# A change to a kernel

A Trainium2 kernel in Tile for eight cores. Each change is traced through the code before it is run; then its result is given, and at the end why.

## The inputs

From the reference program:

~~~python
kernel_name = 'mk_adj_resnorm_d1_adj_r2_fb7ef5'
~~~

The reference program's inputs, by name, type and shape, before any split over the cores:

~~~text
x: bfloat16 [128, 128, 384]
adj: bfloat16 [128, 128, 128]
L0_gnn_Wl: bfloat16 [2, 384, 384]
L0_gnn_bl: bfloat16 [2, 384]
L0_gnn_Ws: bfloat16 [2, 384, 384]
L0_gnn_bs: bfloat16 [2, 384]
L0_gnn_Wr: bfloat16 [2, 384, 384]
L0_gnn_br: bfloat16 [2, 384]
L0_gnn_ln_w: bfloat16 [2, 384]
L0_gnn_ln_b: bfloat16 [2, 384]
~~~

## The kernel

This version passes the check below.

~~~python
import math
import concourse.bass as bass
import concourse.tile as tile
from concourse import mybir
from concourse.kernels.custom_comms.operand import get_peer_info
from concourse.libnrt import PhysicalAddress, logical_to_physical_core_id
AF = mybir.ActivationFunctionType
ALU = mybir.AluOpType
AX = mybir.AxisListType
F32 = mybir.dt.float32
BF16 = mybir.dt.bfloat16
NB = 16
G = 4
NG = NB // G
P = 128
D = 384
C = 3
L = 2
def input_shard_spec():
    return {
        "x": (("core_a", "core_b", "hbm"), None, None),
        "adj": (("core_a", "core_b", "hbm"), None, None),
    }
ORDER = [(0, 0), (1, 0), (2, 0), (0, 1), (3, 0), (1, 1), (2, 1), (3, 1)]
NU = len(ORDER)
PIECES = [(0, 0, 4), (1, 0, 2), (1, 2, 2), (2, 0, 2), (2, 2, 2), (3, 0, 2), (3, 2, 2)]
KAPPA = 2.0 ** -16
ALPHA = KAPPA / math.sqrt(D * 1e-12)
def kernel(tc, ins, outs):
    nc = tc.nc
    x, adj = ins["x"], ins["adj"]
    out = outs[0]
    inv_t = 1.0 / math.sqrt(float(D))
    inv_sqrt_d = 1.0 / math.sqrt(float(D))
    ET = mybir.EngineType
    with (
        tc.sbuf_pool(name="const", bufs=1) as const,
        tc.sbuf_pool(name="work", bufs=2) as work,
        tc.psum_pool(name="pt", bufs=2) as pt,
        tc.psum_pool(name="pu", bufs=2) as pu,
        tc.psum_pool(name="ph", bufs=2) as ph,
        tc.psum_pool(name="pc", bufs=2) as pc,
    ):
        xs = [const.tile([P, G, D], BF16, name=f"x{g}") for g in range(NG)]
        adjs = [const.tile([P, G, P], BF16, name=f"adj{g}") for g in range(NG)]
        biasr = const.tile([P, L, 3, D], BF16, name="biasr")
        gcol_b = const.tile([P, C], BF16, name="gcol_b")
        bcol_b = const.tile([P, C], BF16, name="bcol_b")
        g2 = const.tile([P, D], BF16, name="g2")
        b2 = const.tile([P, D], BF16, name="b2")
        xg = x[:, :, :].rearrange("(b g) i d -> g i b d", g=NG)
        ag = adj[:, :, :].rearrange("(b g) i j -> g i b j", g=NG)
        W = [ins["L0_gnn_W" + t] for t in "lsr"]
        Bv = [ins["L0_gnn_b" + t] for t in "lsr"]
        wraw = {}
        def big():
            return work.tile([P, G * D], BF16, name="big", bufs=6)
        def load_w(l, t, eng):
            wraw[l, t] = big()[:, :C * D].rearrange("p (c d) -> p c d", c=C)
            eng.dma_start(out=wraw[l, t], in_=W[t][l].rearrange("(c p) d -> p c d", p=P))
        def load_bias(l):
            for t in range(3):
                nc.sync.dma_start(
                    out=biasr[:, l, t, :], in_=Bv[t][l, :].unsqueeze(0).broadcast_to([P, D])
                )
        nc.sync.dma_start(out=xs[0][:, 0:2], in_=xg[0][:, 0:2])
        nc.sync.dma_start(out=xs[0][:, 2:4], in_=xg[0][:, 2:4])
        for t in (0, 2, 1):
            load_w(0, t, nc.scalar)
        nc.sync.dma_start(out=adjs[0][:], in_=ag[0])
        load_bias(0)
        nc.sync.dma_start(out=xs[1][:], in_=xg[1])
        nc.sync.dma_start(out=adjs[1][:], in_=ag[1])
        for t in (0, 2, 1):
            load_w(1, t, nc.sync)
        load_bias(1)
        nc.sync.dma_start(out=xs[2][:], in_=xg[2])
        nc.sync.dma_start(out=adjs[2][:], in_=ag[2])
        nc.sync.dma_start(out=gcol_b[:], in_=ins["L0_gnn_ln_w"][0, :].rearrange("(c p) -> p c", p=P))
        nc.sync.dma_start(out=bcol_b[:], in_=ins["L0_gnn_ln_b"][0, :].rearrange("(c p) -> p c", p=P))
        nc.sync.dma_start(out=g2[:], in_=ins["L0_gnn_ln_w"][1, :].unsqueeze(0).broadcast_to([P, D]))
        nc.sync.dma_start(out=b2[:], in_=ins["L0_gnn_ln_b"][1, :].unsqueeze(0).broadcast_to([P, D]))
        nc.sync.dma_start(out=xs[3][:], in_=xg[3])
        nc.sync.dma_start(out=adjs[3][:], in_=ag[3])
        onesb = const.tile([P, P], BF16, name="onesb")
        nc.vector.memset(onesb[:], 1.0)
        ident = const.tile([P, P], BF16, name="ident")
        nc.gpsimd.affine_select(
            out=ident[:], in_=onesb[:], compare_op=ALU.is_equal, fill=0.0,
            base=0, pattern=[[-1, P]], channel_multiplier=1,
        )
        mhalf = const.tile([P, G], F32, name="mhalf")
        nc.vector.memset(mhalf[:], -0.5)
        onef = const.tile([P, 1], F32, name="onef")
        nc.vector.memset(onef[:], 1.0)
        notfirst = const.tile([P, 1], F32, name="notfirst")
        nc.gpsimd.affine_select(
            out=notfirst[:], in_=onef[:], compare_op=ALU.is_gt, fill=0.0,
            base=0, pattern=[[0, 1]], channel_multiplier=1,
        )
        zc = const.tile([P, 2], BF16, name="zc")
        zf = const.tile([P, 2], F32, name="zf")
        nc.vector.memset(zf[:], KAPPA * 1e-10)
        nc.vector.tensor_copy(out=zc[:, 0:1], in_=zf[:, 0:1])
        nc.vector.tensor_copy(out=zf[:, 1:2], in_=zc[:, 0:1])
        nc.vector.tensor_tensor(out=zc[:, 1:2], in0=zf[:, 0:1], in1=zf[:, 1:2], op=ALU.subtract)
        H = [const.tile([P, 2, D + 1], BF16, name=f"H{k}") for k in range(4)]
        for h in H:
            nc.vector.memset(h[:, :, D:D + 1], KAPPA)
        gcol = const.tile([P, C], F32, name="gcol")
        bcol = const.tile([P, C], F32, name="bcol")
        bsum = const.tile([P, L * 3], F32, name="bsum")
        recv = [
            const.tile([P, 7, nb, D], BF16, name=f"recv{k}") for k, (_, _, nb) in enumerate(PIECES)
        ]
        def prep_bias_act(l):
            for t in range(3):
                k = l * 3 + t
                bjunk = work.tile([P, D], BF16, name="junk")
                yield nc.scalar.activation(
                    bjunk[:], biasr[:, l, t, :], AF.Identity, scale=1.0 / D, accum_out=bsum[:, k:k + 1]
                )
        def prep_bias_dve(l):
            for t in range(3):
                k = l * 3 + t
                yield nc.vector.tensor_scalar(
                    out=biasr[:, l, t, :], in0=biasr[:, l, t, :],
                    scalar1=bsum[:, k:k + 1], scalar2=ALPHA, op0=ALU.subtract, op1=ALU.mult,
                )
            yield nc.vector.tensor_copy(out=biasr[0:1, l, 0, :], in_=biasr[0:1, l, 1, :])
        wT = [[const.tile([P, C, D], BF16, name=f"wT{l}_{t}") for t in range(3)] for l in range(L)]
        def prep_w(l, t, c):
            ps = pt.tile([P, 8 * P], BF16, name="tr")[:, :D]
            wsum = work.tile([P, 1], F32, name="wsum", bufs=4)
            wtmp = work.tile([P, D], BF16, name="wtmp", bufs=4)
            def pe():
                for ec in range(C):
                    nc.tensor.transpose(
                        ps[:, ec * P:(ec + 1) * P], wraw[l, t][:, ec, c * P:(c + 1) * P], ident[:]
                    )
            def act():
                nc.scalar.activation(wtmp[:], ps, AF.Identity, accum_out=wsum[:])
            def dve():
                nc.vector.tensor_scalar(
                    out=wsum[:], in0=wsum[:], scalar1=1.0 / D, scalar2=None, op0=ALU.mult
                )
                nc.vector.tensor_scalar(
                    out=wT[l][t][:, c, :], in0=wtmp[:], scalar1=wsum[:], scalar2=ALPHA,
                    op0=ALU.subtract, op1=ALU.mult,
                )
            return pe, act, dve
        adj3 = [const.tile([P, G, 3, P], BF16, name=f"adj3_{g}") for g in range(NG)]
        nts = {}
        class Front:
            def __init__(self, u):
                self.g, self.l = ORDER[u]
            def transposes(self):
                g, l = self.g, self.l
                src = xs[g][:] if l == 0 else nts[g]
                self.tA = pt.tile([P, 8 * P], BF16, name="tr")[:].rearrange("p (k i) -> p k i", k=8)
                for c in range(2):
                    for b in range(G):
                        nc.tensor.transpose(
                            self.tA[:, c * G + b, :], src[:, b, c * P:(c + 1) * P], ident[:]
                        )
                self.tB = pt.tile([P, 8 * P], BF16, name="tr")[:].rearrange("p (k i) -> p k i", k=8)
                for b in range(G):
                    nc.tensor.transpose(self.tB[:, b, :], src[:, b, 2 * P:3 * P], ident[:])
                if l == 0:
                    for b in range(G):
                        nc.tensor.transpose(self.tB[:, G + b, :], adjs[g][:, b, :], ident[:])
            def evacuate(self):
                g, l = self.g, self.l
                self.hT = work.tile([P, C, G, P], BF16, name="hT")
                if l == 0:
                    nc.scalar.copy(self.hT[:, 0:2].rearrange("p c b i -> p (c b) i"), self.tA)
                    nc.scalar.copy(self.hT[:, 2], self.tB[:, :G])
                    at = work.tile([P, G, P], BF16, name="adjT")
                    nc.scalar.copy(at[:], self.tB[:, G:])
                    for t, (op, cm) in enumerate(
                        [(ALU.is_gt, 1), (ALU.is_equal, 1), (ALU.is_gt, -1)]
                    ):
                        nc.gpsimd.affine_select(
                            out=adj3[g][:, :, t, :], in_=at[:], compare_op=op, fill=0.0, base=0,
                            pattern=[[0, G], [-cm, P]], channel_multiplier=cm,
                        )
                else:
                    for c in range(C):
                        ps = self.tA[:, c * G:(c + 1) * G] if c < 2 else self.tB[:, :G]
                        nc.scalar.activation(
                            self.hT[:, c], ps, AF.Relu, scale=gcol[:, c:c + 1], bias=bcol[:, c:c + 1]
                        )
            def scores(self):
                self.u = pu.tile([P, G, P], F32, name="u")
                for b in range(G):
                    for c in range(C):
                        nc.tensor.matmul(
                            self.u[:, b, :], lhsT=self.hT[:, c, b, :], rhs=self.hT[:, c, b, :],
                            start=(b == 0 and c == 0), stop=(c == C - 1), skip_group_check=True,
                        )
            def rowmax(self):
                negm = work.tile([P, G], F32, name="negm")
                nc.vector.tensor_reduce(
                    out=negm[:], in_=self.u[:], axis=AX.X, op=ALU.max, negate=True
                )
                self.dm = work.tile([P, G, P], BF16, name="dm")
                nc.vector.tensor_tensor(
                    out=self.dm[:], in0=ident[:].unsqueeze(1).broadcast_to([P, G, P]),
                    in1=negm[:].unsqueeze(2).broadcast_to([P, G, P]), op=ALU.mult,
                )
            def submax(self):
                nc.tensor.matmul(
                    self.u[:], lhsT=onesb[:], rhs=self.dm[:], start=False, stop=True,
                    skip_group_check=True,
                )
            def exp(self):
                self.et = work.tile([P, G, P], BF16, name="et")
                nc.scalar.activation(self.et[:], self.u[:], AF.Exp, scale=inv_t)
            def mask(self):
                self.dl = work.tile([P, G, 3, P], BF16, name="dl")
                nc.vector.tensor_tensor(
                    out=self.dl[:], in0=self.et[:].unsqueeze(2).broadcast_to([P, G, 3, P]),
                    in1=adj3[self.g][:], op=ALU.mult,
                )
            def diag(self):
                self.dg = pu.tile([P, G, P], F32, name="u")
                nc.tensor.matmul(
                    self.dg[:], lhsT=onesb[:], rhs=self.dl[:, :, 1, :], start=True, stop=True
                )
            def diag_sb(self):
                self.db = work.tile([P, G, P], BF16, name="db")
                nc.scalar.copy(self.db[:], self.dg[:])
            def own_state(self):
                self.hs = work.tile([P, C, G, P], BF16, name="hs")
                nc.vector.tensor_tensor(
                    out=self.hs[:], in0=self.hT[:],
                    in1=self.db[:].unsqueeze(1).broadcast_to([P, C, G, P]), op=ALU.mult,
                )
                nc.vector.tensor_copy(out=self.dl[0:1, :, 0, :], in_=self.db[0:1, :, :])
        fronts = {}
        hps, cps, sss, rr, t2s, ys, sums, sqs = {}, {}, {}, {}, {}, {}, {}, {}
        def unit(s):
            return s // G, s % G, ORDER[s // G][0], ORDER[s // G][1]
        def states(s):
            u, b, g, l = unit(s)
            f = fronts[u]
            for e, t in enumerate((0, 2)):
                hp = ph.tile([P, D], F32, name="hp")
                for c in range(C):
                    nc.tensor.matmul(
                        hp[:], lhsT=f.hT[:, c, b, :], rhs=wT[l][t][:, c, :],
                        start=(c == 0), stop=(c == C - 1),
                    )
                hps[s, e] = hp
        def states_sb(s):
            u, b, g, l = unit(s)
            h = H[s % len(H)]
            nc.vector.scalar_tensor_tensor(
                out=h[:, 0, :D], in0=hps.pop((s, 0))[:], scalar=notfirst[:], in1=biasr[:, l, 0, :],
                op0=ALU.mult, op1=ALU.add,
            )
            nc.vector.tensor_tensor(
                out=h[:, 1, :D], in0=hps.pop((s, 1))[:], in1=biasr[:, l, 2, :], op=ALU.add
            )
        def context(s):
            u, b, g, l = unit(s)
            f, h = fronts[u], H[s % len(H)]
            cp = cps[s] = pc.tile([P, D + 1], F32, name="cp")
            for c in range(C):
                nc.tensor.matmul(
                    cp[:, :D], lhsT=f.hs[:, c, b, :], rhs=wT[l][1][:, c, :],
                    start=(c == 0), stop=False, skip_group_check=True,
                )
            for e, t in enumerate((0, 2)):
                nc.tensor.matmul(
                    cp[:], lhsT=f.dl[:, b, t, :], rhs=h[:, e, :], start=False, stop=False,
                    skip_group_check=True,
                )
            for k in range(2):
                nc.tensor.matmul(
                    cp[:, D:D + 1], lhsT=f.et[:, b, :], rhs=zc[:, k:k + 1], start=False, stop=(k == 1),
                    skip_group_check=True,
                )
        def square(s):
            ss = work.tile([P, 1], F32, name="ss", bufs=4)
            junk = work.tile([P, D + 1], BF16, name="junk1")
            nc.scalar.activation(junk[:], cps[s][:], AF.Square, scale=inv_sqrt_d, accum_out=ss[:])
            r = rr[s] = work.tile([P, 1], F32, name="r", bufs=4)
            nc.gpsimd.tensor_tensor(out=r[:], in0=ss[:], in1=mhalf[:, 0:1], op=ALU.pow)
        def normed1(s):
            u, b, g, l = unit(s)
            if b == 0:
                nts[g] = big()[:].rearrange("p (b d) -> p b d", b=G)
            nc.scalar.activation(
                nts[g][:, b, :], cps.pop(s)[:, :D], AF.Identity, scale=rr.pop(s)[:]
            )
        def normed2(s):
            t0 = work.tile([P, D], BF16, name="t0")
            nc.scalar.activation(t0[:], cps.pop(s)[:, :D], AF.Identity, scale=rr.pop(s)[:])
            t1 = work.tile([P, D], BF16, name="t1")
            nc.gpsimd.tensor_tensor(out=t1[:], in0=t0[:], in1=g2[:], op=ALU.mult)
            t2 = t2s[s] = work.tile([P, D], BF16, name="t2", bufs=3)
            nc.gpsimd.tensor_tensor(out=t2[:], in0=t1[:], in1=b2[:], op=ALU.add)
        def normed2_dve(s):
            t1 = work.tile([P, D], BF16, name="t1")
            nc.vector.scalar_tensor_tensor(
                out=t1[:], in0=cps.pop(s)[:, :D], scalar=rr.pop(s)[:], in1=g2[:],
                op0=ALU.mult, op1=ALU.mult,
            )
            t2 = t2s[s] = work.tile([P, D], BF16, name="t2", bufs=3)
            nc.vector.tensor_tensor(out=t2[:], in0=t1[:], in1=b2[:], op=ALU.add)
        def residual(s):
            u, b, g, l = unit(s)
            if b == 0:
                ys[g] = big()[:].rearrange("p (b d) -> p b d", b=G)
                sums[g] = work.tile([P, G], F32, name="sums")
                sqs[g] = work.tile([P, G], F32, name="sqs")
            nc.vector.scalar_tensor_tensor(
                out=ys[g][:, b, :], in0=t2s.pop(s)[:], scalar=0.0, in1=xs[g][:, b, :],
                op0=ALU.max, op1=ALU.add, accum_out=sums[g][:, b:b + 1],
            )
        def residual_sq(s):
            u, b, g, l = unit(s)
            junk = work.tile([P, D], BF16, name="junk")
            nc.scalar.activation(
                junk[:], ys[g][:, b, :], AF.Square, scale=inv_sqrt_d, accum_out=sqs[g][:, b:b + 1]
            )
        stat = {}
        def stats(k):
            g, b0, nb = PIECES[k]
            sm, sq = sums[g][:, b0:b0 + nb], sqs[g][:, b0:b0 + nb]
            mu = work.tile([P, G], F32, name="mu")[:, :nb]
            v = work.tile([P, G], F32, name="v")[:, :nb]
            rs = work.tile([P, G], F32, name="rs")[:, :nb]
            nc.vector.scalar_tensor_tensor(
                out=v, in0=sm, scalar=-1.0 / (D * D), in1=sm, op0=ALU.mult, op1=ALU.mult
            )
            nc.vector.tensor_tensor(out=v, in0=v, in1=sq, op=ALU.add)
            nc.vector.tensor_scalar(
                out=v, in0=v, scalar1=0.0, scalar2=1e-5, op0=ALU.max, op1=ALU.add
            )
            nc.gpsimd.tensor_tensor(out=rs, in0=v, in1=mhalf[:, :nb], op=ALU.pow)
            nc.vector.tensor_scalar(out=mu, in0=sm, scalar1=1.0 / D, scalar2=None, op0=ALU.mult)
            stat[k] = mu, rs
        def result(k):
            g, b0, nb = PIECES[k]
            mu, rs = stat.pop(k)
            for j in range(nb):
                nc.vector.tensor_scalar(
                    out=xs[g][:, b0 + j, :], in0=ys[g][:, b0 + j, :],
                    scalar1=mu[:, j:j + 1], scalar2=rs[:, j:j + 1],
                    op0=ALU.subtract, op1=ALU.mult,
                )
        o_cols = out[:, :, :].rearrange("(r b g) p f -> g b p r f", r=8, g=NG)
        o_rows = out[:, :, :].rearrange("(k g) p f -> g p k f", g=NG)
        def exchange(cc, k):
            g, b0, nb = PIECES[k]
            nc.sync.dma_start(out=o_rows[g][:, b0:b0 + nb], in_=xs[g][:, b0:b0 + nb])
            for arm in tc.SwitchCoreId([ET.Pool, ET.SP], n=128):
                base = arm.logical - arm.logical % 8
                me = arm.logical % 8
                pa = [
                    PhysicalAddress.from_phys(
                        logical_to_physical_core_id(base + r, arm.node_id_4), node_id=arm.node_id_4
                    )
                    for r in range(8)
                ]
                peers = [get_peer_info(p, pa[0]) for p in pa]
                if me == 0:
                    n = sum(bin(q.peer_dma_mask).count("1") for q in peers[1:])
                    got = recv[k][:]
                    cc.wait_inc(cc.sems[k], n, acquire=[got])
                    if nb == G:
                        nc.sync.dma_start(
                            out=o_rows[g][:, G:], in_=got.rearrange("p r b f -> p (r b) f")
                        )
                    else:
                        for b in range(nb):
                            nc.sync.dma_start(out=o_cols[g][b0 + b][:, 1:], in_=got[:, :, b, :])
                else:
                    q = peers[me]
                    cc.remote_dma(
                        recv[k][:, me - 1], xs[g][:, b0:b0 + nb], remote_sem=cc.sems[k],
                        pid=q.peer_pid, routing_id=q.peer_routing_id,
                        dma_engine_mask=q.peer_dma_mask,
                    )
        NS = NU * G
        plan = {}
        def at(s, phase, fn):
            plan.setdefault((s, phase), []).append(fn)
        for u in range(1, NU):
            f = fronts[u] = Front(u)
            s0 = (u - 1) * G
            if u > 1:
                at(s0 - 1, "pe_y", f.transposes)
                at(s0, "act_front", f.evacuate)
            at(s0 + 1, "pe_x", f.scores)
            at(s0 + 1, "dve_front", f.rowmax)
            at(s0 + 2, "pe_x", f.submax)
            at(s0 + 2, "act_front", f.exp)
            at(s0 + 2, "dve_front", f.mask)
            at(s0 + 3, "pe_x", f.diag)
            at(s0 + 3, "act_front", f.diag_sb)
            at(s0 + 3, "dve_front", f.own_state)
        for s in range(NS):
            u, b, g, l = unit(s)
            at(s + 1, "act_sq", lambda s=s: square(s))
            if l == 0:
                at(s + 1, "act_n", lambda s=s: normed1(s))
            elif s < NS - 2:
                at(s + 1, "act_n", lambda s=s: normed2(s))
                at(s + 2, "dve_fin", lambda s=s: residual(s))
                at(s + 3, "act_first", lambda s=s: residual_sq(s))
            else:
                at(s + 1, "dve_fin", lambda s=s: normed2_dve(s))
                at(s + 1, "dve_fin", lambda s=s: residual(s))
                at(s + 2, "act_first", lambda s=s: residual_sq(s))
        for k, (g, b0, nb) in enumerate(PIECES):
            u = ORDER.index((g, 1))
            s = u * G + b0 + nb - 1
            d = 3 if s < NS - 2 else 2
            at(s + d, "dve_end", lambda k=k: stats(k))
            at(s + d, "dve_out", lambda k=k: result(k))
            at(s + d, "exchange", k)
        todo = [(1, t, c) for t in (0, 2, 1) for c in range(C)]
        free = [s for s in range(NS) if s % G != 3]
        for (l, t, c), s in zip(todo, free):
            box = []
            def start(l=l, t=t, c=c, box=box):
                box.extend(prep_w(l, t, c))
                box[0]()
            at(s, "pe_y", start)
            at(s + 1, "act_late", lambda box=box: box[1]())
            at(s + 2, "dve_late", lambda box=box: box[2]())
        at(3, "act_late", lambda: list(prep_bias_act(1)))
        def late_consts():
            list(prep_bias_dve(1))
            nc.vector.tensor_copy(out=gcol[:], in_=gcol_b[:])
            nc.vector.tensor_copy(out=bcol[:], in_=bcol_b[:])
        at(4, "dve_late", late_consts)
        f = fronts[0] = Front(0)
        f.transposes()
        f.evacuate()
        f.scores()
        f.rowmax()
        f.submax()
        f.exp()
        f.mask()
        f.diag()
        f.diag_sb()
        f.own_state()
        for t in (0, 2, 1):
            for c in range(C):
                for fn in prep_w(0, t, c):
                    fn()
        for i in prep_bias_act(0):
            tc.keep_in_program_order(i)
        for i in prep_bias_dve(0):
            tc.keep_in_program_order(i)
        fronts[1].transposes()
        fronts[1].evacuate()
        with tc.collective(
            replica_groups=[list(range(8))], shared_outs=[r[:] for r in recv], sems=len(PIECES)
        ) as cc, tc.manual_schedule(engines={ET.PE, ET.Activation, ET.DVE, ET.Pool}):
            states(0)
            states_sb(0)
            for s in range(NS + 8):
                def run(*phases):
                    for p in phases:
                        for fn in plan.pop((s, p), []):
                            fn()
                if s + 1 < NS:
                    states(s + 1)
                    states_sb(s + 1)
                run("act_first", "act_sq", "pe_x", "act_front", "act_n", "dve_front", "dve_fin")
                run("dve_end", "act_late", "dve_late", "dve_out")
                if s < NS:
                    context(s)
                run("pe_y")
                if s == G * 3:
                    cc.wait_entry_barrier(synchronizes=[])
                for k in plan.pop((s, "exchange"), []):
                    exchange(cc, k)
        assert not plan, plan.keys()
~~~

## The check

Each version is built for the chip and then run in the instruction-level simulator with its race detector on. The run must end, and the outputs must be finite and agree with the reference within bounds. A version can fail by a data race, a semaphore race, a deadlock, NaN or inf, wrong values, a read of memory that it has not written, or a refusal by the build. The simulator fills memory that was never written with NaN and refuses most reads of bytes that still belong to an earlier tile. Tile gives a tile its slot at its first write; tiles of one tag take their slots in the order in which the code first writes them, while other ready work may be reordered; a deadlock over slots is found when the kernel is built.

## Change 1, to the kernel above

~~~diff
--- before.py
+++ after.py
@@ -44,6 +44,7 @@
         xs = [const.tile([P, G, D], BF16, name=f"x{g}") for g in range(NG)]
         adjs = [const.tile([P, G, P], BF16, name=f"adj{g}") for g in range(NG)]
         biasr = const.tile([P, L, 3, D], BF16, name="biasr")
+        bcols = const.tile([P, 3, L, C], BF16, name="bcols")
         gcol_b = const.tile([P, C], BF16, name="gcol_b")
         bcol_b = const.tile([P, C], BF16, name="bcol_b")
         g2 = const.tile([P, D], BF16, name="g2")
@@ -68,6 +69,8 @@
         for t in (0, 2, 1):
             load_w(0, t, nc.scalar)
         nc.sync.dma_start(out=adjs[0][:], in_=ag[0])
+        for t in range(3):
+            nc.sync.dma_start(out=bcols[:, t], in_=Bv[t][:, :].rearrange("l (c p) -> p l c", p=P))
         load_bias(0)
         nc.sync.dma_start(out=xs[1][:], in_=xg[1])
         nc.sync.dma_start(out=adjs[1][:], in_=ag[1])
@@ -113,42 +116,63 @@
         recv = [
             const.tile([P, 7, nb, D], BF16, name=f"recv{k}") for k, (_, _, nb) in enumerate(PIECES)
         ]
-        def prep_bias_act(l):
-            for t in range(3):
-                k = l * 3 + t
-                bjunk = work.tile([P, D], BF16, name="junk")
-                yield nc.scalar.activation(
-                    bjunk[:], biasr[:, l, t, :], AF.Identity, scale=1.0 / D, accum_out=bsum[:, k:k + 1]
-                )
+        def bias_sums():
+            ps = pu.tile([P, G, P], F32, name="u")[:, 0, :L * 3]
+            for c in range(C):
+                nc.tensor.matmul(
+                    ps, lhsT=onesb[:], rhs=bcols[:, :, :, c].rearrange("p t l -> p (t l)"),
+                    start=(c == 0), stop=(c == C - 1), skip_group_check=True,
+                )
+            nc.vector.tensor_scalar(
+                out=bsum[:], in0=ps, scalar1=1.0 / D, scalar2=None, op0=ALU.mult
+            )
         def prep_bias_dve(l):
             for t in range(3):
-                k = l * 3 + t
+                k = t * L + l
                 yield nc.vector.tensor_scalar(
                     out=biasr[:, l, t, :], in0=biasr[:, l, t, :],
                     scalar1=bsum[:, k:k + 1], scalar2=ALPHA, op0=ALU.subtract, op1=ALU.mult,
                 )
             yield nc.vector.tensor_copy(out=biasr[0:1, l, 0, :], in_=biasr[0:1, l, 1, :])
         wT = [[const.tile([P, C, D], BF16, name=f"wT{l}_{t}") for t in range(3)] for l in range(L)]
-        def prep_w(l, t, c):
+        nmean = const.tile([P, L, 3, C], F32, name="nmean")
+        wsums = {}
+        def weight_sums(l, ts):
+            if l not in wsums:
+                wsums[l] = pu.tile([P, G, P], F32, name="u")[:, 0, :9].rearrange(
+                    "p (t c) -> p t c", t=3
+                )
+            for t in ts:
+                for c in range(C):
+                    for ec in range(C):
+                        nc.tensor.matmul(
+                            wsums[l][:, t, c:c + 1], lhsT=wraw[l, t][:, ec, c * P:(c + 1) * P],
+                            rhs=onesb[:, 0:1], start=(ec == 0), stop=(ec == C - 1),
+                            skip_group_check=True,
+                        )
+        def weight_means(l, t0, t1):
+            nc.vector.tensor_scalar(
+                out=nmean[:, l, t0:t1], in0=wsums[l][:, t0:t1], scalar1=-ALPHA / D, scalar2=None,
+                op0=ALU.mult,
+            )
+        def prep_w(l, t, c, eng):
             ps = pt.tile([P, 8 * P], BF16, name="tr")[:, :D]
-            wsum = work.tile([P, 1], F32, name="wsum", bufs=4)
-            wtmp = work.tile([P, D], BF16, name="wtmp", bufs=4)
             def pe():
                 for ec in range(C):
                     nc.tensor.transpose(
                         ps[:, ec * P:(ec + 1) * P], wraw[l, t][:, ec, c * P:(c + 1) * P], ident[:]
                     )
-            def act():
-                nc.scalar.activation(wtmp[:], ps, AF.Identity, accum_out=wsum[:])
-            def dve():
-                nc.vector.tensor_scalar(
-                    out=wsum[:], in0=wsum[:], scalar1=1.0 / D, scalar2=None, op0=ALU.mult
-                )
-                nc.vector.tensor_scalar(
-                    out=wT[l][t][:, c, :], in0=wtmp[:], scalar1=wsum[:], scalar2=ALPHA,
-                    op0=ALU.subtract, op1=ALU.mult,
-                )
-            return pe, act, dve
+            def sb():
+                if eng is nc.scalar:
+                    eng.activation(
+                        wT[l][t][:, c, :], ps, AF.Identity, scale=ALPHA, bias=nmean[:, l, t, c:c + 1]
+                    )
+                else:
+                    eng.tensor_scalar(
+                        out=wT[l][t][:, c, :], in0=ps, scalar1=ALPHA, scalar2=nmean[:, l, t, c:c + 1],
+                        op0=ALU.mult, op1=ALU.add,
+                    )
+            return pe, sb
         adj3 = [const.tile([P, G, 3, P], BF16, name=f"adj3_{g}") for g in range(NG)]
         nts = {}
         class Front:
@@ -419,20 +443,20 @@
             u = ORDER.index((g, 1))
             s = u * G + b0 + nb - 1
             d = 3 if s < NS - 2 else 2
-            at(s + d, "dve_end", lambda k=k: stats(k))
+            at(s + d, "dve_first", lambda k=k: stats(k))
             at(s + d, "dve_out", lambda k=k: result(k))
-            at(s + d, "exchange", k)
+            at(s + d + 1, "exchange", k)
         todo = [(1, t, c) for t in (0, 2, 1) for c in range(C)]
-        free = [s for s in range(NS) if s % G != 3]
+        at(0, "pe_y", lambda: weight_sums(1, (0, 1, 2)))
+        at(1, "dve_late", lambda: weight_means(1, 0, 3))
+        free = [s for s in range(1, NS) if s % G != 3]
         for (l, t, c), s in zip(todo, free):
             box = []
             def start(l=l, t=t, c=c, box=box):
-                box.extend(prep_w(l, t, c))
+                box.extend(prep_w(l, t, c, nc.scalar))
                 box[0]()
             at(s, "pe_y", start)
             at(s + 1, "act_late", lambda box=box: box[1]())
-            at(s + 2, "dve_late", lambda box=box: box[2]())
-        at(3, "act_late", lambda: list(prep_bias_act(1)))
         def late_consts():
             list(prep_bias_dve(1))
             nc.vector.tensor_copy(out=gcol[:], in_=gcol_b[:])
@@ -449,12 +473,15 @@
         f.diag()
         f.diag_sb()
         f.own_state()
+        n = 0
         for t in (0, 2, 1):
+            weight_sums(0, (t,))
+            weight_means(0, t, t + 1)
             for c in range(C):
-                for fn in prep_w(0, t, c):
+                for fn in prep_w(0, t, c, nc.scalar if n % 2 else nc.vector):
                     fn()
-        for i in prep_bias_act(0):
-            tc.keep_in_program_order(i)
+                n += 1
+        bias_sums()
         for i in prep_bias_dve(0):
             tc.keep_in_program_order(i)
         fronts[1].transposes()
@@ -471,14 +498,16 @@
                             fn()
                 if s + 1 < NS:
                     states(s + 1)
+                run("act_first", "dve_first", "act_sq")
+                if s + 1 < NS:
                     states_sb(s + 1)
-                run("act_first", "act_sq", "pe_x", "act_front", "act_n", "dve_front", "dve_fin")
-                run("dve_end", "act_late", "dve_late", "dve_out")
+                for k in plan.pop((s, "exchange"), []):
+                    exchange(cc, k)
+                run("pe_x", "act_front", "act_n", "dve_front", "dve_fin")
+                run("act_late", "dve_late", "dve_out")
                 if s < NS:
                     context(s)
                 run("pe_y")
                 if s == G * 3:
                     cc.wait_entry_barrier(synchronizes=[])
-                for k in plan.pop((s, "exchange"), []):
-                    exchange(cc, k)
         assert not plan, plan.keys()
~~~

### Trace

1. The hunks, in order.
- A new const tile `bcols` [P,3,L,C] BF16 takes 36 bytes per partition. It is filled by three DMAs on `nc.sync`.
- `prep_bias_act` is replaced by `bias_sums`, which uses PE into a `pu` tile tagged "u" and then DVE into `bsum`. The index becomes `k = t * L + l`.
- `nmean` [P,L,3,C] F32 is new. `weight_sums` puts column sums of `wraw` into a "u" tile, and `weight_means` scales them.
- `prep_w` now has two stages, PE and one evacuation. The `wsum` and `wtmp` tags are gone.
- `stats` moves to "dve_first", and `exchange` moves one step later and earlier within the step.
- `weight_sums(1, …)` is at (0,"pe_y") and its means at (1,"dve_late"). `free` now starts at 1, and the third stage at `s + 2` is dropped.
- The prologue calls the new helpers. The loop body reorders `states_sb`, the first phases and the exchange.

2. `bcols`: the source "l (c p) -> p l c" gives [128,2,3], which matches `bcols[:, t]`. The matmul operand `bcols[:, :, :, c]` has steps 6 (t) and 3 (l). With L=2, 6 = 2·3, so "(t l)" merges into step 3, count 6. Three matmuls against `onesb` add the 128 partitions for c = 0, 1, 2, which gives the sum over D in column t·2+l. DVE scales by 1/D. `prep_bias_dve` reads `k = t * L + l`, the same column. The values agree with the old accumulator.

3. `weight_sums`: the output column (t,c) at partition p is the sum over ec and rows of `wraw[l, t][:, ec, c*P + p]`. The old accumulator summed the transposed `ps` along its free axis, over the same elements. `scalar1=-ALPHA / D` followed by ALPHA·ps + nmean equals ALPHA·(ps − mean).

4. Do the nine groups in one bank spoil each other? Each uses `start=(ec == 0)`. The Trainium skill's PSUM page says the first-matmul flag clears bits over the bank and quadrants, not data, and that this harms only a group still open. Here ec runs 0, 1, 2 for one column before the next column starts, so no group is open at any clear. Finished columns keep their data.

5. Could the "u" slots deadlock (bufs=2)? Prologue order is u0, dg0, wsums[0], bias, then in the loop wsums[1] (step 0), u1 (step 1), dg1 (step 3).
- u0 ends at `exp`, so wsums[0] takes its place.
- dg0 ends at `diag_sb`, so the bias tile can follow it.
- wsums[1] waits for the last `weight_means(0, …)`.
- u1 at step 1 "pe_x" needs the bias tile's slot, which was freed in the prologue.
- dg1 at step 3 needs wsums[1], read at step 1 "dve_late".
No cycle appears.

6. Are the new evacuations legal? ACT reads PSUM `ps` with an F32 [P,1] bias. DVE reads one PSUM tensor with an F32 pointer scalar in SBUF. Both write BF16 to SBUF. GpSimd touches none of this.

7. `stats` at "dve_first": for d=3, `residual_sq(s)` runs at s+3 "act_first", which the new line `run("act_first", "dve_first", "act_sq")` places ahead. For the last two blocks d=2 and `residual_sq` is at s+2, so the order is again right. The first exchange falls at 15+3+1 = 19, after the entry barrier at step 12. The last falls at 31+2+1 = 34, inside `range(NS + 8)` = 40. The plan empties.

8. Now the new `free`: `range(1, NS)` without s % 4 == 3 gives 1, 2, 4, 5, 6, 8, 9, 10, 12. The nine items of `todo` pair as follows:
- (1,0,0..2) at 1, 2, 4.
- (1,2,0..2) at 5, 6, 8.
- (1,1,0..2) at 9, 10, 12.
Each is transposed at s "pe_y" and written to `wT` at s+1 "act_late".

9. When is each `wT[1]` chunk first read? `ORDER[3]` is (0,1), so blocks 12 to 15 are the first with l=1. `states(12)` is issued at step 11 and reads t=0 and t=2. The latest of those, (1,2,2), is written at step 9 "act_late", so those two are ready.

10. Does t=1 meet its reader? `context(12)` runs in step 12 and issues `rhs=wT[l][1][:, c, :]` for c = 0, 1, 2 with l=1. Chunk 0 is written at step 10 and chunk 1 at step 11. Chunk 2 belongs to s=12: its transposes come from `run("pe_y")`, which stands after `context(s)` in step 12, and its write is at step 13 "act_late". The read of `wT[1][1][:, 2, :]` therefore precedes its only writer in program order.

11. Was that so before? The old `free` was 0, 1, 2, 4, 5, 6, 8, 9, 10, so (1,1,2) was transposed at 10, copied at 11 and written at 12 "dve_late", just ahead of `context(12)`. The shift by one skips 11 and lands on 12. Dropping the third stage gains one step, but s rises by two, so the write moves from step 12 to step 13.

12. Can any dependency rescue it? Tile records the later ACT write as a write after that read, so it would hold the write back until after the matmul. `wT1_1` is a const tile with its own bytes, and chunks 0 and 1 give it its slot. Chunk 2, columns 2·384 to 3·384, has no earlier writer, so the simulator's memory holds NaN there. Blocks 13 onward read it after step 13's "act_late", so the faulty read is block 12's alone, and it occurs on every core.

13. Remaining place: the `big` slots. `nts[0]` at step 1 and `nts[1]` at 5 can take the three layer-0 weight slots, `nts[2]` at 9 takes the third, and `ys[0]` at 14 can take a layer-1 slot. `wraw[1,0]` is last read at step 4, so no stall results.

14. Weighing: the sums, banks, slots and exchange hold. The read in `context(12)` of an unwritten weight chunk is certain on every schedule and comes well before any output. The forecast is a refused or flagged read of never-written memory. NaN spreading through `cp` to the output is the same fault seen later.

Verdict before the run: it reads memory that it has not written, or goes out of bounds (chance of passing: 3 in 100).

### Result

The version read memory that it had not written, or went out of bounds.

~~~text
concourse.bass_interp.WorkerFailure: Worker process crashed during simulation: 1 (exit code 1), 2 (exit code 1), 3 (exit code 1), 4 (exit code 1), 5 (exit code 1), 6 (exit code 1), 7 (exit code 1), 8 (exit code 1)
Worker 1 raised RuntimeError: Attempt to read data for sbuf tensor wT1_1_198 (id: 51) accessed memory that's uninitialized
(The other workers' errors are in this exception's `raised`, and on stderr.)
~~~

## Trying a fix

Steps 10 and 12 found it: `wT1_1` in the message is `wT[1][1]`, whose chunk 2 `context(12)` reads before step 13 writes it. `free` must start at 0 again, which requires `weight_means(1, 0, 3)` ahead of step 1's "act_late", the first reader of `nmean`.

~~~diff
--- before.py
+++ after.py
@@ -449,6 +449,6 @@
         todo = [(1, t, c) for t in (0, 2, 1) for c in range(C)]
         at(0, "pe_y", lambda: weight_sums(1, (0, 1, 2)))
-        at(1, "dve_late", lambda: weight_means(1, 0, 3))
-        free = [s for s in range(1, NS) if s % G != 3]
+        at(1, "dve_first", lambda: weight_means(1, 0, 3))
+        free = [s for s in range(NS) if s % G != 3]
         for (l, t, c), s in zip(todo, free):
             box = []
~~~

The ninth chunk is transposed at step 10 and written at step 11, ahead of `context(12)`. The means are written at step 1 "dve_first", after the sums of step 0 and before the first evacuation. That DVE wait depends only on earlier PE work, and the "tr" tiles of steps 0 to 2 are evacuated before the next front's transposes, so no cycle is expected. A second fault in the moved exchange or the PSUM sums could still show, but looks unlikely. Chance of passing: 88 in 100.

The patched version passed the check.

The run confirms that the chunks and `nmean` are written before their readers in the simulator; the patched version was not run on a chip. The patch cures the fault and gives up only the later placing of layer 1's means and of its nine chunks. Step 1's "act_late" is the first reader of layer 1's part of `nmean` only; the prologue already reads layer 0's part. "`free` must start at 0 again" is too strong: by the code, step 11, which `s % G != 3` skips, also precedes the reader, with its write at step 12 "act_late" (not run).

## Why change 1 failed

The rule comes from the code and the check: when a core's own engines write a tile, the part of it that a matmul reads must be written before that read in the order written, since unwritten memory counts as uninitialized. Before the change the old `free`, which began at 0, kept the last write ahead of `context(12)`.

A chip would be harmed too: by the code, the context matmul would multiply by whatever bytes lie there (not run).

The trace in hindsight. The forecast was right. Steps 8, 9, 10 and 12 decided it, and they hold; step 11's account of the old list also recounts correctly.

The patched version differs from the failing one in two lines, the `free` list and the phase of `weight_means(1, 0, 3)`. Its pass agrees, for the simulator, with what steps 2 to 7 concluded on the column sums sharing one bank, the "u" slots, the bias indices and the moved exchange, though the sums in `wsums[1]` are now read in an earlier phase of step 1 than step 5 assumed.

To carry over. When a schedule list is shifted or filtered, or a pipeline stage is added or dropped, recompute the step of each item's write and compare it with that item's first read, counting the order of phases inside the step.
